# A change to a kernel

A Trainium2 kernel in raw Bass. Each change is traced through the code before it is run; then its result is given, and at the end why.

## The inputs

From the reference program:

~~~python
kernel_name = 'mk_seq_preln_d4_jaxref_r8_3aa8cc'
~~~

The reference program's inputs, by name, type and shape:

~~~text
L0_attn_x: float32 [2, 1024, 128]
L0_attn_gamma_in: float32 [128]
L0_attn_Wq: float32 [128, 1024]
L0_attn_Wk: float32 [128, 1024]
L0_attn_Wv: float32 [128, 1024]
L0_attn_gnn_w: float32 [2, 64, 64]
L0_attn_gnn_b: float32 [2, 64]
L0_attn_lin_w: float32 [64, 64]
L0_attn_lin_b: float32 [64]
L0_attn_Wo: float32 [1024, 128]
L0_attn_gamma_out: float32 [128]
L0_ffn_W1: float32 [128, 512]
L0_ffn_b1: float32 [512]
L0_ffn_quantum_phases: float32 [512]
L0_ffn_quantum_weights_real: float32 [512]
L0_ffn_quantum_weights_imag: float32 [512]
L0_ffn_W2: float32 [512, 128]
L0_ffn_b2: float32 [128]
L1_attn_w_qkv: float32 [192, 128]
L1_attn_w_out: float32 [128, 64]
L1_attn_b_out: float32 [128]
L1_ffn_Wg: float32 [128, 8]
L1_ffn_bg: float32 [8]
L1_ffn_W1: float32 [8, 128, 128]
L1_ffn_b1: float32 [8, 128]
L1_ffn_W2: float32 [8, 128, 128]
L1_ffn_b2: float32 [8, 128]
L2_attn_wg_w: float32 [128, 128]
L2_attn_wg_b: float32 [128]
L2_attn_wq_w: float32 [128, 128]
L2_attn_wq_b: float32 [128]
L2_attn_wk_w: float32 [128, 128]
L2_attn_wk_b: float32 [128]
L2_attn_wv_w: float32 [128, 128]
L2_attn_wv_b: float32 [128]
L2_attn_out_w: float32 [128, 128]
L2_attn_out_b: float32 [128]
L2_ffn_router_w: float32 [8, 128]
L2_ffn_wg: float32 [8, 128, 512]
L2_ffn_wu: float32 [8, 128, 512]
L2_ffn_wd: float32 [8, 512, 128]
L3_attn_W_in: float32 [128, 512]
L3_attn_conv_w: float32 [256, 4]
L3_attn_conv_b: float32 [256]
L3_attn_W_x: float32 [256, 40]
L3_attn_W_dt: float32 [8, 256]
L3_attn_b_dt: float32 [256]
L3_attn_A_log: float32 [256, 16]
L3_attn_D: float32 [256]
L3_attn_W_out: float32 [256, 128]
L3_ffn_gate_w: float32 [8, 128]
L3_ffn_gate_b: float32 [8]
L3_ffn_expert_bias: float32 [8]
L3_ffn_w1: float32 [8, 128, 512]
L3_ffn_b1: float32 [8, 512]
L3_ffn_w2: float32 [8, 512, 128]
L3_ffn_b2: float32 [8, 128]
~~~

## The kernel

This version passes the check below. Parts that the changes do not touch are left out, as marked.

~~~python
from contextlib import ExitStack
import concourse.bass as bass
from concourse import mybir
ALU = mybir.AluOpType
ACT = mybir.ActivationFunctionType
F32 = mybir.dt.float32
F32R = mybir.dt.float32r
BF16 = mybir.dt.bfloat16
I32 = mybir.dt.int32
AX_X = mybir.AxisListType.X
P = 128
NB = 2
SEQ = 1024
TOK = NB * SEQ
TT = TOK // P
ST = SEQ // P
# ... lines 17 to 32 left out
def ln_stats(dve, step, work, src, tiles, waits=None):
    st, mv, ve = work["stats"], work["mv"], work["ve"]
    for t in range(tiles):
        if waits:
            waits(t)
        step.mark(dve.bn_stats(st[:, t, :], src[:, t, :]))
    dve.wait_ge(step.sem, step.n)
    for t in range(tiles):
        step.mark(dve.bn_aggr(mv[:, t, :], st[:, t, :]))
    dve.wait_ge(step.sem, step.n)
    return dve.tensor_scalar(ve[:, 0:tiles], mv[:, 0:tiles, 1], EPS, None, ALU.add)
def ln_rstd(dve, step, work, tiles):
    ve, sd, y, z = work["ve"], work["sd"], work["rstd"], work["newton"]
    step.then_wait(dve, dve.reciprocal(y[:, 0:tiles], sd[:, 0:tiles]))
    step.then_wait(dve, dve.tensor_tensor(z[:, 0:tiles], y[:, 0:tiles], y[:, 0:tiles], ALU.mult))
    step.then_wait(dve, dve.tensor_tensor(z[:, 0:tiles], z[:, 0:tiles], ve[:, 0:tiles], ALU.mult))
    step.then_wait(dve, dve.tensor_scalar(z[:, 0:tiles], z[:, 0:tiles], -0.5, 1.5, ALU.mult, ALU.add))
    step.then_wait(dve, dve.tensor_tensor(y[:, 0:tiles], y[:, 0:tiles], z[:, 0:tiles], ALU.mult))
def ln_work(sb, name, tiles):
    return {
        "stats": sb(name + "_stats", [P, tiles, 6], F32), "mv": sb(name + "_mv", [P, tiles, 2], F32),
        "ve": sb(name + "_ve", [P, tiles], F32), "sd": sb(name + "_sd", [P, tiles], F32),
        "rstd": sb(name + "_rstd", [P, tiles], F32), "newton": sb(name + "_newton", [P, tiles], F32),
# ... lines 56 to 70 left out
def prenorm(nc, name, x, xnT, ident, rounds=1, gamma=None, xn_keep=None, loads=(), gate=None, ahead=()):
    with ExitStack() as ctx:
# ... lines 73 to 75 left out
        bank = [pb(f"turned{n}", [P, 4, P]) for n in range(4)]
# ... lines 77 to 81 left out
        def _(sp):
            for dst, src in loads:
                sp.dma_start(dst[:], src).then_inc(loaded, 16)
            for weights, arrived in ahead:
                for dst, src in weights:
                    sp.dma_start(dst, src).then_inc(arrived, 16)
        @block.vector
        def _(dve):
            step = Count(step_done)
            src = x
            for r in range(rounds):
                ln_stats(dve, step, work, src, TT).then_inc(ve_ready, 1)
                dve.wait_ge(root_ready, r + 1)
                ln_rstd(dve, step, work, TT)
                for t in range(TT):
                    ins = dve.tensor_scalar(xn[:, t, :], src[:, t, :], work["mv"][:, t, 0:1],
# ... lines 98 to 102 left out
                src = xn
# ... lines 104 to 133 left out
def l0_attention(nc, d, x, xnT, ident, norm):
    with ExitStack() as ctx:
# ... lines 136 to 162 left out
        E = sb("E", [P, 2, 36 * P])
        acc = sb("acc", [P, 2, SEQ - P])
# ... lines 165 to 171 left out
        S = sb("S", [P, ST * 2, DH])
        S2 = sb("S2", [P, ST * 2, DH])
        UT = sb("UT", [P, SEQ])
        FT = sb("FT", [P, SEQ])
        AO = sb("AO", [P, ST * 2, DH])
        OT = sb("OT", [P, PAIRS, SEQ])
# ... lines 178 to 185 left out
        agg = [pb(f"agg{n}", [P, 512]) for n in range(2)]
        turn = pb("turn", [P, 4 * P])
        prod = pb("prod", [P, 4 * P])
        pool_step = sem("pool_step")
# ... lines 190 to 197 left out
        acc_done, s_ready, s_read, small_ready = sem("acc_done"), sem("s_ready"), sem("s_read"), sem("small_ready")
        agg1_ready, ut_kept, uturned, ao_done = sem("agg1_ready"), sem("ut_kept"), sem("uturned"), sem("ao_done")
# ... lines 200 to 205 left out
        dve_step, dve_out, y_ready, y_kept = sem("dve_step"), sem("dve_out"), sem("y_ready"), sem("y_kept")
        ve_ready, root_ready = sem("ve_ready"), sem("root_ready")
        ecol = [sum(SEQ - P * k for k in range(jt)) for jt in range(ST)]
        def e_tile(h, jt, it):
            at = ecol[jt] + (it - jt) * P
            return E[:, h, at:at + P]
        def hi(h):
            return slice(h * DH, (h + 1) * DH)
# ... lines 214 to 216 left out
        through = [sum(1 for p in pieces if p[0] <= jt) for jt in range(ST)]
        NMAX = 12
        def pair(r):
            return ring[r][:, :].rearrange("p (h c) -> p h c", c=512)
# ... lines 221 to 240 left out
        def _(sp):
# ... lines 242 to 247 left out
            for b in range(NB):
# ... lines 249 to 251 left out
                if b < NB - 1:
                    weights(slice(0, P), PAIRS * (b + 1))
        @block.gpsimd
        def _(pool):
            pool.memset(one[:, :], 1.0).then_inc(pool_step, 1)
            pool.memset(cap[:, :], 3.0e38).then_inc(pool_step, 1)
            pool.wait_ge(pool_step, 2)
            pool.affine_select(out=cap[:, :], in_=cap[:, :], compare_op=ALU.is_ge, fill=-1.0e38, base=0,
                               pattern=[[1, P]], channel_multiplier=-1).then_inc(pool_step, 1)
            pool.wait_ge(const_in, NCONST)
            def add_bias(src, row):
                return src, gnnb[row][:, :].unsqueeze(1).broadcast_to([P, 4, P])
            def keep_vb(u):
                for c in range(2):
                    pool.wait_ge(v_kept, u * 2 + (c + 1))
                    t = slice(4 * c, 4 * c + 4)
                    pool.tensor_tensor(VB[:, t, :], *add_bias(VH[:, t, :], 0), ALU.add).then_inc(vb_done, 1)
            def body(g, prev, nb):
                wait(pool, s_ready, g)
                for jt in range(1, ST):
                    pool.wait_ge(exp_done, g * NP + through[jt])
                    w = SEQ - P * jt
                    dst = acc[:, :, SEQ - P - w:SEQ - P]
                    if jt == 1:
                        src = E[:, :, P:SEQ]
                    else:
                        src = dst
                        pool.wait_ge(acc_done, g * 7 + (jt - 1))
                    pool.tensor_tensor(dst, src, E[:, :, ecol[jt]:ecol[jt] + w], ALU.add).then_inc(acc_done, 1)
# ... lines 281 to 289 left out
                for c in range(2):
                    pool.wait_ge(gelu1_done, g * 2 + (c + 1))
                    t = slice(4 * c, 4 * c + 4)
                    pool.tensor_tensor(heads8(G, c), F1[:, t, :].rearrange("p a (h w) -> p (a h) w", w=DH),
                                       spread(small[:, 2, 8 * c:8 * c + 8], [P, 8, DH]), ALU.mult).then_inc(own_done, 1)
                for c in range(2):
                    t = slice(4 * c, 4 * c + 4)
# ... lines 297 to 302 left out
        def _(act):
            def keep_hi(src, dst, ready, kept, scale, u):
                act.wait_ge(ready, u + 1)
                act.activation(dst[:, :], src[:, :], ACT.Copy, scale=scale).then_inc(kept, 1)
# ... lines 307 to 309 left out
            def keep_v(u):
                for c in range(2):
# ... lines 312 to 314 left out
                    t = slice(4 * c, 4 * c + 4)
                    act.activation(VH[:, t, :], v[:, :, 0:P], ACT.Copy).then_inc(v_kept, 1)
                    act.activation(VW[:, t, :], v[:, :, P:2 * P], ACT.Copy).then_inc(vw_kept, 1)
            def keep_mrows(u):
                act.wait_ge(mrow_ready, u * 2 + 1)
                act.activation(top[hi(0), :], ring[0][hi(0), :], ACT.Copy, scale=-1.0).then_inc(top_kept, 1)
# ... lines 321 to 333 left out
            def body(g, prev, nb):
                for k in range(NP):
# ... lines 336 to 341 left out
                    at = ecol[jt] + c0
                    act.activation(E[:, :, at:at + n], pair(k % 2)[:, :, 0:n], ACT.Exp).then_inc(exp_done, 1)
                    if k == 9 and nb is not None:
                        keep_comp(g + 1)
                    if k == 10:
                        act.wait_ge(agg1_ready, g * 2 + 1)
                        act.activation(half(UT, 0), agg[0][:, :], ACT.Copy).then_inc(ut_kept, 1)
# ... lines 349 to 354 left out
                act.activation(half(UT, 1), agg[1][:, :], ACT.Copy).then_inc(ut_kept, 1)
# ... lines 356 to 365 left out
                for c in range(2):
# ... lines 367 to 369 left out
                    act.activation(half(UT, c), agg[c][:, :], ACT.Copy).then_inc(u2_kept, 1)
# ... lines 371 to 380 left out
        def _(pe):
            pe.wait_ge(const_in, NCONST)
            pe.wait_ge(cast_done, 4)
            pe.wait_ge(pool_step, 3)
# ... lines 385 to 387 left out
            def project(dst, part, b, ready):
                for c in range(2):
                    mm = pe.matmul(half(dst, c), wp[:, part * P:(part + 1) * P],
# ... lines 391 to 401 left out
            def row_part(u, it, r, c0, c1):
                for h in range(2):
                    mm = pe.matmul(pair(r)[:, h, 0:c1 - c0], QH[hi(h), it * P:(it + 1) * P], KH[hi(h), c0:c1],
                                   start=True, stop=c1 <= it * P)
                if c1 > it * P:
                    for h in range(2):
                        mm = pe.matmul(pair(r)[:, h, it * P - c0:c1 - c0], identb[:, :], mask[:, :], start=False, stop=True)
                mm.then_inc(rowmax_ready, 1)
            def row_scores(u, *tiles):
                for it in tiles:
# ... lines 412 to 435 left out
            def score(u, k):
# ... lines 437 to 442 left out
                keys = slice(jt * P, (jt + 1) * P)
                at = slice(P * jt + c0, P * jt + c0 + n)
                out = pair(k % 2)
                for a, b in ((KH, QH), (KH, QL), (KL, QH)):
                    for h in range(2):
                        pe.matmul(out[:, h, 0:n], a[hi(h), keys], b[hi(h), at], start=a is KH and b is QH, stop=False,
# ... lines 449 to 451 left out
                for h in range(2):
                    mm = pe.matmul(out[:, h, 0:n], part[hi(h), :], top[hi(h), at], start=False, stop=True,
                                   skip_group_check=True)
                mm.then_inc(score_ready, 1)
            def aggregate(feats, jt, c, last=True):
                lo, hi = max(512 * c, P * jt), 512 * (c + 1)
                at = ecol[jt] - P * jt
                for h in range(2):
                    cols = slice(h * DH, (h + 1) * DH)
                    mm = pe.matmul(agg[c][cols, lo - 512 * c:512], feats[:, jt, cols], E[:, h, at + lo:at + hi],
                                   start=(jt == 0), stop=(jt == 4 * c + 3 and last), skip_group_check=True)
                return mm
            def add_own(g, c):
                pe.wait_ge(own_done, g * 2 + (c + 1))
                for t in range(4):
                    at = 8 * c + 2 * t
                    mm = pe.matmul(agg[c][:, t * P:(t + 1) * P], G[:, at:at + 2, :].rearrange("p a w -> p (a w)"), ident[:, :],
# ... lines 469 to 479 left out
            def row_sums(g, prev, *tiles):
                for it in tiles:
# ... lines 482 to 486 left out
                    else:
                        pe.wait_ge(acc_done, g * 7 + it)
                    for h in range(2):
                        src = e_tile(h, 0, 0) if it == 0 else acc[:, h, (it - 1) * P:it * P]
                        mm = pe.matmul(prod[:, 2 * it + h:2 * it + h + 1], src, one[:, :], start=True, stop=True)
                if it == ST - 1:
                    mm.then_inc(s_ready, 1)
            def turn_u(g, prev, c):
                pe.wait_ge(ut_kept, g * 2 + (c + 1))
# ... lines 496 to 501 left out
                for t in range(4):
                    at = (4 * c + t) * P
                    mm = pe.transpose(turn[:, t * P:(t + 1) * P], UT[:, at:at + P], ident[:, :])
                mm.then_inc(uturned, 1)
            def product(l, c, ready):
                for t in range(4):
                    at = (4 * c + t) * P
                    mm = pe.matmul(prod[:, t * P:(t + 1) * P], UT[:, at:at + P], gnn[l][:, :], start=True, stop=True)
                mm.then_inc(ready, 1)
            def product1(g, c):
                pe.wait_ge(ut_kept, g * 2 + (c + 1))
# ... lines 513 to 630 left out
            def last(b):
                pe.wait_ge(ot_kept, 2 * PAIRS * (b + 1))
                for it in range(ST):
                    if it >= 2:
                        pe.wait_ge(y_kept, ST * b + it - 1)
                    for q in range(PAIRS):
                        mm = pe.matmul(agg[it % 2][:, 0:P], OT[:, q, it * P:(it + 1) * P], wo[:, q, :],
                                       start=(q == 0), stop=(q == PAIRS - 1))
                    mm.then_inc(y_ready, 1)
# ... lines 640 to 643 left out
        def _(dve):
            dve.wait_ge(const_in, NCONST)
            dve.wait_ge(pool_step, 3)
# ... lines 647 to 656 left out
            def row_max(u, *tiles):
                for it in tiles:
                    w = (it + 1) * P
                    if it < 4:
                        dve.wait_ge(rowmax_ready, u * NMAX + (it + 1))
                        dve.tensor_reduce(mx[:, :, it], pair(it % 2)[:, :, 0:w], AX_X, ALU.max).then_inc(max_done, 1)
                    else:
                        n = 4 + 2 * (it - 4)
                        dve.wait_ge(rowmax_ready, u * NMAX + (n + 1))
                        dve.tensor_reduce(mx[:, :, it], pair(0)[:, :, :], AX_X, ALU.max).then_inc(max_done, 1)
                        dve.wait_ge(rowmax_ready, u * NMAX + (n + 2))
                        dve.tensor_reduce(mxb[:, :, it - 4], pair(1)[:, :, 0:w - 512], AX_X, ALU.max).then_inc(max_done, 1)
# ... lines 669 to 671 left out
            def keep_mrow(u):
                dve.wait_ge(mrow_ready, u * 2 + 2)
                dve.tensor_scalar(top[hi(1), :], ring[1][hi(1), :], -1.0, None, ALU.mult).then_inc(mrow_kept, 1)
            def own_score(u, jt):
                k = head_piece[jt]
                dve.wait_ge(score_ready, u * NP + (k + 1))
                block = pair(k % 2)[:, :, 0:P]
# ... lines 679 to 682 left out
                for h in range(2):
                    dve.scalar_tensor_tensor(scrap[:, :], pair(k % 2)[:, h, 0:P], 1.0, ident[:, :], ALU.mult, ALU.mult,
# ... lines 685 to 693 left out
            def sums(g):
                step = Count(dve_step, g * UNIT)
                dve.wait_ge(s_ready, g + 1)
# ... lines 697 to 702 left out
                step.then_wait(dve, dve.reciprocal(small[:, 0:2, :], small[:, 0:2, :]))
                dve.tensor_tensor(small[:, 3, :], small[:, 2, :], small[:, 0, :], ALU.mult).then_inc(small_ready, 1)
            def scaled(dst, g, c, ready, done):
                dve.wait_ge(ready, g * 2 + (c + 1))
                dve.tensor_tensor(heads8(dst, c), as_heads(prod), spread(small[:, 0, 8 * c:8 * c + 8], [P, 8, DH]),
# ... lines 708 to 722 left out
            def keep_out(n, at, c):
                dve.wait_ge(ot_ready, n * 2 - (1 - c))
                flat = OT[:, :, :].rearrange("p a b -> p (a b)")
                if isinstance(at, int):
                    dst = OT[:, at - 1, c * 512:(c + 1) * 512]
                else:
                    dst = flat[:, bass.ds(at * SEQ + (c * 512 - SEQ), 512)]
                dve.tensor_scalar(dst, prod[:, :], linb[:, :], None, ALU.add).then_inc(ot_kept, 1)
# ... lines 731 to 772 left out
            def last(b):
# ... lines 774 to 776 left out
                for it in range(ST):
                    dve.wait_ge(y_ready, ST * b + it + 1)
                    dve.tensor_copy(Y[:, it, :], agg[it % 2][:, 0:P]).then_inc(y_kept, 1)
# ... lines 780 to 804 left out
def l0_ffn(nc, d, x, xnT, ident, norm):
    F = d["f0_w1"].shape[1]
    FC = F // P
    with ExitStack() as ctx:
# ... lines 809 to 823 left out
        hid_ready, angle_kept, turns_kept, y_ready = sem("hid_ready"), sem("angle_kept"), sem("turns_kept"), sem("y_ready")
# ... lines 825 to 837 left out
        def _(act):
# ... lines 839 to 852 left out
            def sine(n):
                act.wait_ge(y_ready, n + 1)
# ... lines 855 to 871 left out
        def _(dve):
# ... lines 873 to 878 left out
            def reduce(n):
# ... lines 880 to 886 left out
                dve.tensor_scalar(s, s, PI_IN, -PI_IN, ALU.min, ALU.max).then_inc(y_ready, 1)
# ... lines 888 to 901 left out
                s = x[:, 4 * g:4 * g + 4, :]
                dve.tensor_tensor(s, outp[g % 2][:, :, :], s, ALU.add).then_inc(out_kept, 1)
            for n in range(1, N):
                reduce(n)
                if n % FC == 2 and n > FC:
                    add(n // FC - 1)
            add(3)
        @block.tensor
        def _(pe):
            pe.wait_ge(w_in, 64)
            def down(g):
                if g >= 2:
                    pe.wait_ge(out_kept, g - 1)
                for c in range(FC):
                    pe.wait_ge(act_ready, FC * g + c + 1)
                    for t in range(4):
                        mm = pe.matmul(outp[g % 2][:, t, :], a[:, g % 2, c, t * P:(t + 1) * P], w2[:, c, :],
                                       start=(c == 0 and t == 0), stop=(c == FC - 1), skip_group_check=True)
                mm.then_inc(out_ready, 1)
            def hidden(n):
                g, c = items[n]
                if n >= HIDS:
                    pe.wait_ge(act_ready, n - HIDS + 1)
                pe.matmul(hid[n % HIDS][:, :], w1[:, c * P:(c + 1) * P], xnT[:, g * 512:(g + 1) * 512],
                          start=True, stop=False, skip_group_check=True).then_inc(hid_ready, 1)
            def add_sine(n):
                g, c = items[n]
                pe.wait_ge(sine_done, n + 1)
                pe.wait_ge(angle_kept, n + 1)
                if n == 0:
                    pe.wait_ge(coef_ready, FC)
                pe.matmul(hid[n % HIDS][:, :], diag[:, c, :], y[:, n % WORKS, :], start=False, stop=True,
                          skip_group_check=True).then_inc(sum_ready, 1)
            for n in range(3):
                hidden(n)
            for n in range(N):
                add_sine(n)
                if n + 3 < N:
                    hidden(n + 3)
                if n % FC == 1 and n > FC:
                    down(n // FC - 1)
            down(3)
def l1_attention(nc, d, x, xnT, ident, norm):
    DI = d["a1_out"].shape[0]
    scale = DI ** -0.5
    with ExitStack() as ctx:
        sb, pb, sem = scope(nc, ctx, "l1a")
        wqkv, wout, bout = sb("wqkv", [P, 3 * DI]), sb("wout", [2 * DI, P]), sb("bout", [P, P])
        maskf = sb("maskf", [P, P])
        w_in = sem("w_in")
        norm([(((wqkv[:, :], d["a1_qkv"]), (maskf[:, :], d["cmask"]), (wout[0:DI, :], d["a1_out"]),
                (wout[DI:2 * DI, :], d["a1_out"]), (bout[:, :], d["a1_bout"].partition_broadcast(P))), w_in)])
        mask, identb = sb("mask", [P, P], BF16), sb("identb", [P, P], BF16)
        identr, part = sb("identr", [P, P], F32R), sb("part", [P, P], F32R)
        one = sb("one", [P, 1])
        QH, KH, QL, KL = (sb(n, [P, SEQ], F32R) for n in ("QH", "KH", "QL", "KL"))
        top = sb("top", [P, SEQ], F32R)
        E = sb("E", [P, 2, 36 * P])
        acc = sb("acc", [P, 2, SEQ - P])
        VH = sb("VH", [P, ST, P])
        UT = sb("UT", [P, SEQ])
        mx, mxb = sb("mx", [P, 2, ST], F32R), sb("mxb", [P, 2, ST // 2], F32R)
        rs = sb("rs", [P, 2, ST])
        ring = [pb(f"ring{n}", [P, SEQ]) for n in range(2)]
        agg = [pb(f"agg{n}", [P, 512]) for n in range(2)]
        vp = [pb(f"vp{n}", [P, 512]) for n in range(2)]
        pool_step, cast_done = sem("pool_step"), sem("cast_done")
        q_ready, k_ready, v_ready, v_kept = sem("q_ready"), sem("k_ready"), sem("v_ready"), sem("v_kept")
        q_hi, k_hi, q_lo, k_lo = sem("q_hi"), sem("k_hi"), sem("q_lo"), sem("k_lo")
        rowmax_ready, max_done, max_all = sem("rowmax_ready"), sem("max_done"), sem("max_all")
        mrow_ready, top_kept, mrow_kept = sem("mrow_ready"), sem("top_kept"), sem("mrow_kept")
        score_ready, exp_done, masked, acc_done = sem("score_ready"), sem("exp_done"), sem("masked"), sem("acc_done")
        agg_ready, ut_kept, s_ready, rs_ready = sem("agg_ready"), sem("ut_kept"), sem("s_ready"), sem("rs_ready")
        y_ready, y_added = sem("y_ready"), sem("y_added")
        ecol = [sum(SEQ - P * k for k in range(jt)) for jt in range(ST)]
        pieces = [(jt, c0) for jt in range(ST) for c0 in range(0, SEQ - P * jt, 512)]
        through = [sum(1 for p in pieces if p[0] <= jt) for jt in range(ST)]
        def hi(b):
            return slice(b * DI, (b + 1) * DI)
        def pair(r):
# ... lines 982 to 987 stand in the diff
            pool.memset(one[:, :], 1.0).then_inc(pool_step, 1)
            pool.wait_ge(w_in, 80)
            pool.wait_ge(k_lo, 1)
            pool.tensor_tensor(x[:, :, :], x[:, :, :], bout[:, :].unsqueeze(1).broadcast_to([P, TT, P]),
                               ALU.add).then_inc(pool_step, 1)
            for jt in range(ST):
                pool.wait_ge(exp_done, through[jt])
                for b in range(2):
# ... lines 996 to 1009 stand in the diff
            act.activation(QH[:, :], ring[0][:, :], ACT.Copy, scale=scale).then_inc(q_hi, 1)
            act.wait_ge(k_ready, 1)
            act.activation(KH[:, :], ring[1][:, :], ACT.Copy).then_inc(k_hi, 1)
            for b in range(2):
                act.wait_ge(v_ready, b + 1)
                act.activation(VH[:, :, hi(b)], vp[b][:, :].rearrange("p (t w) -> p t w", w=DI), ACT.Copy).then_inc(v_kept, 1)
            act.wait_ge(mrow_ready, 1)
            act.activation(top[hi(0), :], ring[0][hi(0), :], ACT.Copy, scale=-1.0).then_inc(top_kept, 1)
            for k, (jt, c0) in enumerate(pieces):
                act.wait_ge(score_ready, k + 1)
                n = min(512, SEQ - P * jt - c0)
                at = ecol[jt] + c0
                act.activation(E[:, :, at:at + n], pair(k % 2)[:, :, 0:n], ACT.Exp).then_inc(exp_done, 1)
                if k == 10:
                    act.wait_ge(agg_ready, 1)
                    act.activation(half(UT, 0), agg[0][:, :], ACT.Copy).then_inc(ut_kept, 1)
            act.wait_ge(agg_ready, 2)
            act.activation(half(UT, 1), agg[1][:, :], ACT.Copy).then_inc(ut_kept, 1)
        @block.tensor
        def _(pe):
            pe.wait_ge(w_in, 80)
            def project(dst, at, ready):
                for c in range(2):
                    for b in range(2):
                        mm = pe.matmul(dst[hi(b), c * 512:(c + 1) * 512], wqkv[:, at:at + DI],
                                       xnT[:, b * SEQ + c * 512:b * SEQ + (c + 1) * 512], start=True, stop=True)
                mm.then_inc(ready, 1)
            def values(b):
                for t in range(ST):
                    mm = pe.matmul(vp[b][:, t * DI:(t + 1) * DI], xnT[:, b * SEQ + t * P:b * SEQ + (t + 1) * P],
                                   wqkv[:, 2 * DI:3 * DI], start=True, stop=True)
                mm.then_inc(v_ready, 1)
            def row_part(it, r, c0, c1):
                for b in range(2):
                    mm = pe.matmul(pair(r)[:, b, 0:c1 - c0], QH[hi(b), it * P:(it + 1) * P], KH[hi(b), c0:c1],
                                   start=True, stop=c1 <= it * P)
                if c1 > it * P:
                    for b in range(2):
                        mm = pe.matmul(pair(r)[:, b, it * P - c0:c1 - c0], identb[:, :], mask[:, :], start=False, stop=True)
                mm.then_inc(rowmax_ready, 1)
            def row_scores(it):
                w = (it + 1) * P
                if it < 4:
                    if it == 0:
                        pe.wait_ge(cast_done, 4)
                        pe.wait_ge(q_lo, 1)
                        pe.wait_ge(k_hi, 1)
                    elif it == 1:
                        pe.wait_ge(k_lo, 1)
                    else:
                        pe.wait_ge(max_done, it - 1)
                    row_part(it, it % 2, 0, w)
                else:
                    for r in range(2):
                        pe.wait_ge(max_done, 3 + r if it == 4 else 4 + 2 * (it - 5) + (r + 1))
                        row_part(it, r, 512 * r, min(w, 512 * (r + 1)))
            def score(k):
                jt, c0 = pieces[k]
                if k == 0:
                    pe.wait_ge(top_kept, 1)
                elif k > 1:
                    pe.wait_ge(exp_done, k - 1)
                n = min(512, SEQ - P * jt - c0)
                keys = slice(jt * P, (jt + 1) * P)
                at = slice(P * jt + c0, P * jt + c0 + n)
                out = pair(k % 2)
                for a, q in ((KH, QH), (KH, QL), (KL, QH)):
                    for b in range(2):
                        pe.matmul(out[:, b, 0:n], a[hi(b), keys], q[hi(b), at], start=a is KH and q is QH, stop=False,
                                  skip_group_check=True)
                if k == 0:
                    pe.wait_ge(mrow_kept, 1)
                for b in range(2):
                    mm = pe.matmul(out[:, b, 0:n], part[hi(b), :], top[hi(b), at], start=False, stop=True,
                                   skip_group_check=True)
                mm.then_inc(score_ready, 1)
            def attend(jt):
                pe.wait_ge(exp_done, through[jt])
                pe.wait_ge(masked, 2 * jt + 2)
                for c in range(2):
                    if c == 0 and jt >= 4:
                        continue
                    lo, end = max(512 * c, P * jt), 512 * (c + 1)
                    at = ecol[jt] - P * jt
                    for b in range(2):
                        mm = pe.matmul(agg[c][hi(b), lo - 512 * c:512], VH[:, jt, hi(b)], E[:, b, at + lo:at + end],
                                       start=(jt == 0), stop=(jt == 4 * c + 3), skip_group_check=True)
                    if jt == 4 * c + 3:
                        mm.then_inc(agg_ready, 1)
            def row_sums(*tiles):
                for it in tiles:
                    if it == 0:
                        pe.wait_ge(pool_step, 1)
                        pe.wait_ge(masked, 2)
                    else:
                        pe.wait_ge(acc_done, it)
# ... lines 1106 to 1113 stand in the diff
            row_scores(0)
            row_scores(1)
            values(1)
            for it in range(2, ST):
                row_scores(it)
            pe.wait_ge(max_all, 1)
            for b in range(2):
                for it in range(ST):
                    mm = pe.matmul(ring[b][:, it * P:(it + 1) * P], mx[:, b, it:it + 1].broadcast_to([P, P]),
                                   identr[:, :], start=True, stop=True)
                mm.then_inc(mrow_ready, 1)
            score(0)
            score(1)
            pe.wait_ge(v_kept, 2)
            for jt in range(ST):
                if jt < ST - 1:
                    for k in range(through[jt], through[jt + 1]):
                        score(k)
                if jt == 5:
# ... lines 1133 to 1148 stand in the diff
            dve.wait_ge(pool_step, 1)
            dve.tensor_copy(mask[:, :], maskf[:, :]).then_inc(cast_done, 1)
            dve.tensor_copy(identb[:, :], ident[:, :]).then_inc(cast_done, 1)
            dve.tensor_copy(identr[:, :], ident[:, :]).then_inc(cast_done, 1)
            dve.tensor_scalar(part[:, :], one[:, 0:1].broadcast_to([P, P]), 1.0 / DI, None, ALU.mult).then_inc(cast_done, 1)
            dve.wait_ge(q_hi, 1)
            dve.scalar_tensor_tensor(QL[:, :], ring[0][:, :], scale, QH[:, :], ALU.mult, ALU.subtract).then_inc(q_lo, 1)
            dve.wait_ge(k_hi, 1)
            dve.tensor_tensor(KL[:, :], ring[1][:, :], KH[:, :], ALU.subtract).then_inc(k_lo, 1)
            for it in range(ST):
                w = (it + 1) * P
                if it < 4:
                    dve.wait_ge(rowmax_ready, it + 1)
                    dve.tensor_reduce(mx[:, :, it], pair(it % 2)[:, :, 0:w], AX_X, ALU.max).then_inc(max_done, 1)
                else:
                    n = 4 + 2 * (it - 4)
                    dve.wait_ge(rowmax_ready, n + 1)
                    dve.tensor_reduce(mx[:, :, it], pair(0)[:, :, :], AX_X, ALU.max).then_inc(max_done, 1)
                    dve.wait_ge(rowmax_ready, n + 2)
                    dve.tensor_reduce(mxb[:, :, it - 4], pair(1)[:, :, 0:w - 512], AX_X, ALU.max).then_inc(max_done, 1)
            dve.wait_ge(max_done, 12)
# ... lines 1170 to 1187 stand in the diff
    step.then_wait(dve, dve.tensor_reduce(best, score, AX_X, ALU.max))
    step.then_wait(dve, dve.tensor_tensor(rank, score, spread(best, shape), ALU.is_ge))
    step.then_wait(dve, dve.tensor_tensor(rank, rank, prio, ALU.mult))
    step.then_wait(dve, dve.tensor_reduce(best, rank, AX_X, ALU.max))
    step.then_wait(dve, dve.tensor_tensor(pick, rank, spread(best, shape), ALU.is_equal))
def gate_top1(nc, name, d, keys, x, ident, pick, norm):
    wkey, bkeys, b2key = keys
    with ExitStack() as ctx:
        sb, pb, sem = scope(nc, ctx, name)
        wg, b2 = sb("wg", [P, NE]), sb("b2", [NE, P])
        bias = [sb(f"bias{n}", [P, NE]) for n in range(len(bkeys))]
        prio = sb("prio", [P, NE])
        score, rank, best = sb("score", [P, TT, NE]), sb("rank", [P, TT, NE]), sb("best", [P, TT])
        pickT = sb("pickT", [NE, TT, P])
        lg = pb("lg", [P, TT, NE])
        loads = [(wg, d[wkey]), (b2, d[b2key]), (prio, d["prio"].partition_broadcast(P))]
        norm(loads + [(t, d[k].partition_broadcast(P)) for t, k in zip(bias, bkeys)], (wg, lg))
        pt = [pb(f"pt{n}", [NE, 4, P]) for n in range(2)]
        bb = [pb(f"bb{n}", [P, 4, P]) for n in range(2)]
        dve_step, pick_ready = sem("dve_step"), sem("pick_ready")
        pt_ready, pt_kept, bb_ready, bb_added = sem("pt_ready"), sem("pt_kept"), sem("bb_ready"), sem("bb_added")
        block = ctx.enter_context(nc.Block(no_gpsimd_drain=True))
        @block.tensor
        def _(pe):
            pe.wait_ge(pick_ready, 1)
            for g in range(4):
                if g >= 2:
                    pe.wait_ge(pt_kept, g - 1)
                for t in range(4):
                    mm = pe.transpose(pt[g % 2][:, t, :], pick[:, 4 * g + t, :], ident[:, :])
                mm.then_inc(pt_ready, 1)
                pe.wait_ge(pt_kept, g + 1)
                if g >= 2:
                    pe.wait_ge(bb_added, g - 1)
                for t in range(4):
                    mm = pe.matmul(bb[g % 2][:, t, :], pickT[:, 4 * g + t, :], b2[:, :], start=True, stop=True)
                mm.then_inc(bb_ready, 1)
        @block.scalar
        def _(act):
            for g in range(4):
                act.wait_ge(pt_ready, g + 1)
                act.activation(pickT[:, 4 * g:4 * g + 4, :], pt[g % 2][:, :, :], ACT.Copy).then_inc(pt_kept, 1)
        @block.vector
        def _(dve):
            step = Count(dve_step)
            shape = [P, TT, NE]
            src = lg
            for t in bias:
                step.then_wait(dve, dve.tensor_tensor(score[:, :, :], src[:, :, :],
                                                      t[:, :].unsqueeze(1).broadcast_to(shape), ALU.add))
                src = score
            first_best(dve, step, pick[:, :, :], score[:, :, :], best[:, :], rank[:, :, :],
                       prio[:, :].unsqueeze(1).broadcast_to(shape), shape)
            dve.engine_nop().then_inc(pick_ready, 1)
            for g in range(4):
                dve.wait_ge(bb_ready, g + 1)
                s = x[:, 4 * g:4 * g + 4, :]
                dve.tensor_tensor(s, bb[g % 2][:, :, :], s, ALU.add).then_inc(bb_added, 1)
def dense_weights(nc, ctx, name, d, keys):
    upkeys, b1key, downkey = keys
    F = d[upkeys[0]].shape[1]
    FC = F // P
    sb, pb, sem = scope(nc, ctx, name + "w")
    up = [[sb(f"up{j}_{u}", [P, F]) for u in range(len(upkeys))] for j in range(2)]
    down = [sb(f"down{j}", [P, FC, P]) for j in range(2)]
    b1 = [sb(f"b1_{j}", [P, FC]) for j in range(2)]
    w_in = [sem("w_in0"), sem("w_in1")]
    ahead = []
    for e in range(2):
        rows = slice(e * P, (e + 1) * P)
        first = [(up[e][u][:, :], d[k][rows, :]) for u, k in enumerate(upkeys)]
        first += [(down[e][:, :, :].rearrange("p a b -> p (a b)"), d[downkey][rows, :])]
        if b1key is not None:
            first += [(b1[e][:, :], d[b1key][rows, :])]
        ahead += [(first, w_in[e])]
    return (up, down, b1, w_in), ahead
def experts_dense(nc, name, kind, d, keys, x, xnT, cw, held):
    upkeys, b1key, downkey = keys
    NU = len(upkeys)
    F = d[upkeys[0]].shape[1]
# ... lines 1268 to 1367 left out
def l2_attention(nc, d, x, xnT, ident, norm):
    NH = 16
    W = 3 * P + 1
    with ExitStack() as ctx:
# ... lines 1372 to 1384 left out
        O, OT = sb("O", [P, TT, P]), sb("OT", [P, TT, P])
# ... lines 1386 to 1457 left out
        def _(act):
            act.wait_ge(w_in, 7 * 16)
            for b in range(NB):
# ... lines 1461 to 1463 left out
                s = slice(b * ST, (b + 1) * ST)
# ... lines 1465 to 1474 left out
        def _(dve):
            step = Count(dve_step)
            dve.wait_ge(w_in, 7 * 16)
            for b in range(NB):
                s = slice(b * ST, (b + 1) * ST)
# ... lines 1480 to 1492 left out
                step.then_wait(dve, dve.reciprocal(KGV[:, s, P:2 * P], KGV[:, s, P:2 * P]))
# ... lines 1494 to 1504 left out
            for n in range(TT // 2):
                dve.wait_ge(num_ready, n + 1)
                ps = ring[n % 2][:, 0:2 * (P + NH)].rearrange("p (j w) -> p j w", j=2)
                s = slice(2 * n, 2 * n + 2)
                step.then_wait(dve, dve.tensor_scalar(z[:, s, :], ps[:, :, P:P + NH], 1e-6, None, ALU.add))
                step.then_wait(dve, dve.reciprocal(z[:, s, :], z[:, s, :]))
# ... lines 1511 to 1528 left out
def l2_moe(nc, d, x, xnT, ident, norm):
    with ExitStack() as ctx:
# ... lines 1531 to 1538 left out
        with ExitStack() as early:
# ... lines 1540 to 1542 left out
            lg = early.enter_context(nc.psum_tensor("moe_lg", [P, TT, NE], F32))
# ... lines 1544 to 1547 left out
def route_slots(nc, d, ident, lg, prio, digits, same, pickrow, XR, XS, idx, W, slots, Y, w_in, slots_set, y_set):
    R = P // NE
    DIGITS = 8
    with ExitStack() as ctx:
# ... lines 1552 to 1575 left out
        dve_step, pool_step = sem("dve_step"), sem("pool_step")
# ... lines 1577 to 1579 left out
        def _(sp):
# ... lines 1581 to 1583 left out
            sp.wait_ge(pool_step, 1)
# ... lines 1585 to 1593 left out
        def _(pool):
            step = Count(pool_step)
# ... lines 1596 to 1604 left out
            pool.wait_ge(pool_step, step.n)
# ... lines 1606 to 1637 left out
        def _(dve):
# ... lines 1639 to 1647 left out
            step.then_wait(dve, dve.reciprocal(tot[:, :], tot[:, :]))
# ... lines 1649 to 1656 left out
            step.then_wait(dve, dve.reciprocal(tot[:, :], tot[:, :]))
# ... lines 1658 to 1661 left out
            dve.wait_ge(pool_step, 6)
# ... lines 1663 to 1718 left out
def expert_slots(nc, x, ident, XR, XS, idx, W, slots, Y, w_in, slots_set, y_set):
    FC = 4
    with ExitStack() as ctx:
# ... lines 1722 to 1764 left out
        def _(pe):
# ... lines 1766 to 1774 left out
            def up(e):
                for c in range(FC):
                    n = e * FC + c
                    wait(pe, act_ready, n - 1)
                    cols = slice(e * CAP, (e + 1) * CAP)
# ... lines 1780 to 1782 left out
            def down(e):
                pe.wait_ge(act_ready, (e + 1) * FC)
                for j, s0, s1 in tiles_of(e):
                    if s0 == j * P and j >= 4:
                        pe.wait_ge(out_kept, j - 3)
                    r = slice(s0 - j * P, s1 - j * P)
# ... lines 1789 to 1846 left out
def l3_moe(nc, d, x, xnT, ident, out, norm):
    with ExitStack() as ctx:
# ... lines 1849 to 1860 left out
        with ExitStack() as early:
# ... lines 1862 to 1865 left out
            lg = early.enter_context(nc.psum_tensor("me3_lg", [P, TT, NE], F32))
# ... lines 1867 to 1871 left out
def gate_slots(nc, d, lg, prio, before, bias, b1, XR, XS, idx, eid, pick, b1t, W1, W2, slots, w1_in, w2_in, slots_set):
    with ExitStack() as ctx:
# ... lines 1874 to 1879 left out
        tileno, after, eidf = sb("tileno", [P, TJ]), sb("after", [P, TJ, NE]), sb("eidf", [P, TJ])
# ... lines 1881 to 1885 left out
        dve_step, pool_step, ids_made, blank_ready = sem("dve_step"), sem("pool_step"), sem("ids_made"), sem("blank_ready")
# ... lines 1887 to 1897 left out
        def _(pool):
            step = Count(pool_step)
# ... lines 1900 to 1908 left out
            pool.wait_ge(pool_step, step.n)
# ... lines 1910 to 1913 left out
            pool.wait_ge(pool_step, step.n)
            pool.wait_ge(ids_made, 1)
        @block.tensor
        def _(pe):
            pe.wait_ge(pool_step, 7)
# ... lines 1919 to 1932 left out
        def _(dve):
            step = Count(dve_step)
            shape = [P, TT, NE]
            src = lg
            for t in bias:
                step.then_wait(dve, dve.tensor_tensor(score[:, :, :], src[:, :, :],
                                                      t[:, :].unsqueeze(1).broadcast_to(shape), ALU.add))
                src = score
# ... lines 1941 to 1943 left out
            dve.wait_ge(pool_step, 7)
# ... lines 1945 to 1985 left out
        bank = [pb(f"bank{n}", [P, 4, P]) for n in range(4)]
# ... lines 1987 to 2117 left out
def l3_mixer(nc, d, x, xnT, ident, norm):
    DI = d["m_conv"].shape[0]
    HALF = DI // P
# ... lines 2121 to 2124 left out
    with ExitStack() as ctx:
# ... lines 2126 to 2131 left out
        wout = sb("wout", [P, HALF, P])
        sel1 = sb("sel1", [96, 2 * NS])
        w_in = sem("w_in")
        loads = ((win, "m_win"), (conv, "m_conv3"), (convb, "m_convb"), (wdt8, "m_wx_dt"), (wbc, "m_wx_bc"), (wdt, "m_wdt"),
                 (bdt, "m_bdt"), (A, "m_alog3"), (Dp, "m_D"), (wout, "m_wout"), (sel1, "sel32"))
        NW = 16 * len(loads)
        norm([([(dst[:], d[k]) for dst, k in loads], w_in)])
# ... lines 2139 to 2167 left out
        scanned, summed, y_ready = sem("scanned"), sem("summed"), sem("y_ready")
# ... lines 2169 to 2186 left out
        def _(pe):
# ... lines 2188 to 2249 left out
            for b in range(NB):
                pe.wait_ge(ysum_ready, HALF * (b + 1))
                for g in range(2):
                    for t in range(4):
                        for h in range(HALF):
                            tok = b * SEQ + (4 * g + t) * P
                            mm = pe.matmul(outp[b][:, g * 512 + t * P:g * 512 + (t + 1) * P], XC[:, h, tok:tok + P], wout[:, h, :],
# ... lines 2257 to 2307 left out
        def _(pool):
# ... lines 2309 to 2314 left out
            def finish(b, h):
                s = XC[:, h, b * SEQ:(b + 1) * SEQ]
                pool.wait_ge(ysum_read, HALF * b + h + 1)
                pool.tensor_tensor(s, s, SZ[:, h, b * SEQ:(b + 1) * SEQ], ALU.mult).then_inc(ysum_ready, 1)
            for k in range(PIECES):
# ... lines 2320 to 2327 left out
                if n == 3 and b:
                    finish(b - 1, h)
# ... lines 2330 to 2332 left out
            for h in range(HALF):
                finish(NB - 1, h)
        @block.vector
        def _(dve):
# ... lines 2337 to 2349 left out
            for b in range(NB):
                c = slice(b * SEQ, (b + 1) * SEQ)
# ... lines 2352 to 2354 left out
            for b in range(NB):
                c = slice(b * SEQ, (b + 1) * SEQ)
# ... lines 2357 to 2380 left out
            for h in range(HALF):
                for b in range(NB):
                    c = slice(b * SEQ, (b + 1) * SEQ)
                    dve.tensor_tensor(du_of(h, b), DT[:, h, c], XC[:, h, c], ALU.mult).then_inc(du_ready, 1)
            def finish(b, h):
                s = XC[:, h, b * SEQ:(b + 1) * SEQ]
                dve.wait_ge(summed, HALF * (NS * (b + 1) - 1) + h + 1)
                dve.scalar_tensor_tensor(s, s, Dp[:, h:h + 1], ysum[h][:, :], ALU.mult, ALU.add).then_inc(ysum_read, 1)
            for k in range(PIECES):
# ... lines 2390 to 2393 left out
                for c in range(2):
                    half = slice(c * 512, (c + 1) * 512)
# ... lines 2396 to 2400 left out
                if n == 1 and b:
                    finish(b - 1, h)
# ... lines 2403 to 2408 left out
            for h in range(HALF):
                finish(NB - 1, h)
            for b in range(NB):
                for g in range(2):
                    dve.wait_ge(out_ready, NB * b + g + 1)
                    s = x[:, b * ST + 4 * g:b * ST + 4 * g + 4, :]
                    dve.tensor_tensor(s, outp[b][:, g * 512:(g + 1) * 512].rearrange("p (t w) -> p t w", t=4), s,
                                      ALU.add).then_inc(y_ready, 1)
def more_layouts(a, out):
# ... lines 2418 to 2426 left out
    for h in range(2):
        r = slice(h * DH, (h + 1) * DH)
# ... lines 2429 to 2534 left out
~~~

## The check

Each version is built for the chip and then run in the instruction-level simulator with its race detector on. The run must end, and the outputs must be finite and agree with the reference within bounds. A version can fail by a data race, a semaphore race, a deadlock, NaN or inf, wrong values, a read of memory that it has not written, or a refusal by the build. The simulator fills memory that was never written with NaN and refuses most reads of bytes that still belong to an earlier tile.

## Change 1, to the kernel above

~~~diff
--- before.py
+++ after.py
@@ -982,6 +982,8 @@
             return ring[r][:, :].rearrange("p (h c) -> p h c", c=512)
         def half(t, c):
             return t[:, c * 512:(c + 1) * 512]
+        def out_of(c, b):
+            return pair(1)[:, b, :] if c else (agg[0], vp[1])[b][:, :]
         block = ctx.enter_context(nc.Block(no_gpsimd_drain=True))
         @block.gpsimd
         def _(pool):
@@ -996,14 +998,6 @@
                     tile = E[:, b, ecol[jt]:ecol[jt] + P]
                     pool.affine_select(out=tile, in_=tile, compare_op=ALU.is_ge, fill=0.0, base=0,
                                        pattern=[[1, P]], channel_multiplier=-1).then_inc(masked, 1)
-                if jt:
-                    w = SEQ - P * jt
-                    dst = acc[:, :, P * (jt - 1):SEQ - P]
-                    src = E[:, :, P:SEQ] if jt == 1 else dst
-                    pool.wait_ge(masked, 2 * jt + 2)
-                    if jt > 1:
-                        pool.wait_ge(acc_done, jt - 1)
-                    pool.tensor_tensor(dst, src, E[:, :, ecol[jt]:ecol[jt] + w], ALU.add).then_inc(acc_done, 1)
         @block.scalar
         def _(act):
             act.wait_ge(q_ready, 1)
@@ -1106,8 +1100,16 @@
                     for b in range(2):
                         src = E[:, b, 0:P] if it == 0 else acc[:, b, (it - 1) * P:it * P]
                         mm = pe.matmul(vp[0][:, b * ST + it:b * ST + it + 1], src, one[:, :], start=True, stop=True)
-                if it == ST - 1:
+                if it in (4, ST - 1):
                     mm.then_inc(s_ready, 1)
+            def outputs(c):
+                pe.wait_ge(ut_kept, c + 1)
+                for t in range(4):
+                    for b in range(2):
+                        it = 4 * c + t
+                        mm = pe.matmul(out_of(c, b)[:, t * P:(t + 1) * P], UT[hi(b), it * P:(it + 1) * P], wout[hi(b), :],
+                                       start=True, stop=True)
+                mm.then_inc(y_ready, 1)
             project(ring[0], 0, q_ready)
             project(ring[1], DI, k_ready)
             values(0)
@@ -1133,16 +1135,12 @@
                     row_sums(0, 1, 2)
                 if jt == 6:
                     row_sums(3, 4)
+                if jt == 7:
+                    outputs(0)
                 attend(jt)
+            pe.wait_ge(rs_ready, 1)
             row_sums(5, 6, 7)
-            for c in range(2):
-                pe.wait_ge(ut_kept, c + 1)
-                for t in range(4):
-                    for b in range(2):
-                        it = 4 * c + t
-                        mm = pe.matmul(pair(c)[:, b, t * P:(t + 1) * P], UT[hi(b), it * P:(it + 1) * P], wout[hi(b), :],
-                                       start=True, stop=True)
-                mm.then_inc(y_ready, 1)
+            outputs(1)
         @block.vector
         def _(dve):
             dve.wait_ge(w_in, 80)
@@ -1170,18 +1168,34 @@
             dve.tensor_tensor(mx[:, :, 4:8], mx[:, :, 4:8], mxb[:, :, :], ALU.max).then_inc(max_all, 1)
             dve.wait_ge(mrow_ready, 2)
             dve.tensor_scalar(top[hi(1), :], ring[1][hi(1), :], -1.0, None, ALU.mult).then_inc(mrow_kept, 1)
-            dve.wait_ge(s_ready, 1)
-            dve.reciprocal(rs[:, :, :].rearrange("p a b -> p (a b)"), vp[0][:, 0:2 * ST]).then_inc(rs_ready, 1)
-            dve.wait_ge(rs_ready, 1)
-            dve.wait_ge(pool_step, 2)
-            for c in range(2):
+            def row_total(jt):
+                dst = acc[:, :, P * (jt - 1):SEQ - P]
+                src = E[:, :, P:SEQ] if jt == 1 else dst
+                dve.wait_ge(masked, 2 * jt + 2)
+                if jt > 1:
+                    dve.wait_ge(acc_done, jt - 1)
+                dve.tensor_tensor(dst, src, E[:, :, ecol[jt]:ecol[jt] + SEQ - P * jt], ALU.add).then_inc(acc_done, 1)
+            def inverses(c):
+                tiles = slice(4 * c, 4 * c + 4)
+                dve.wait_ge(s_ready, c + 1)
+                dve.reciprocal(rs[:, :, tiles], vp[0][:, 0:2 * ST].rearrange("p (b t) -> p b t", t=ST)[:, :, tiles]).then_inc(rs_ready, 1)
+            def finish(c):
+                dve.wait_ge(rs_ready, c + 1)
+                dve.wait_ge(pool_step, 2)
                 dve.wait_ge(y_ready, c + 1)
                 for t in range(4):
                     for b in range(2):
                         it = 4 * c + t
                         s = x[:, b * ST + it, :]
-                        dve.scalar_tensor_tensor(s, pair(c)[:, b, t * P:(t + 1) * P], rs[:, b, it:it + 1], s,
+                        dve.scalar_tensor_tensor(s, out_of(c, b)[:, t * P:(t + 1) * P], rs[:, b, it:it + 1], s,
                                                  ALU.mult, ALU.add).then_inc(y_added, 1)
+            for jt in range(1, ST):
+                if jt == 7:
+                    inverses(0)
+                row_total(jt)
+            finish(0)
+            inverses(1)
+            finish(1)
             dve.wait_ge(y_added, 2 * ST)
 NE = 8
 def first_best(dve, step, pick, score, best, rank, prio, shape):
~~~

### Trace

1. The diff, hunk by hunk, all inside `l1_attention`.
- Hunk 1 adds `out_of(c, b)`: `agg[0]` or `vp[1]` for c = 0, `pair(1)[:, b, :]` for c = 1.
- Hunk 2 removes the `acc` adds from GpSimd, with their waits on `masked` and `acc_done`.
- Hunk 3 makes `row_sums` raise `s_ready` at `it` = 4 and 7, and adds `outputs(c)`.
- Hunk 4 calls `outputs(0)` before `attend(7)`, puts `pe.wait_ge(rs_ready, 1)` before `row_sums(5, 6, 7)`, and ends with `outputs(1)`.
- Hunk 5 moves the `acc` adds to VectorE as `row_total`, and splits the reciprocal and the final add into `inverses(c)` and `finish(c)`.

2. Counts. `pieces` holds two pieces for jt = 0 to 3 (widths 1024, 896, 768, 640) and one for jt = 4 to 7, 12 in all. `through` = [2, 4, 6, 8, 9, 10, 11, 12]. Piece 10 is jt = 6, piece 11 is jt = 7. `ecol` = [0, 1024, 1920, 2688, 3328, 3840, 4224, 4480], ending at 4608 = 36·128. Each of `agg[n]` and `vp[n]` is 512 fp32 columns, one bank. Two rings of two banks, two `agg` and two `vp` make 8 banks, unchanged.

3. `row_total`. For jt = 1: `dst` is `acc[:, :, 0:896]`, `src` is `E[:, :, 128:1024]`, the second input is `E[:, :, 1024:1920]`. For jt = 4 it is 384:896 against 3328:3840. For jt = 7 it is 768:896 against 4480:4608. The widths agree. All operands are SBUF and start at partition 0.
Are the `E` reads ordered? `dve.wait_ge(masked, 2 * jt + 2)` follows GpSimd's `pool.wait_ge(exp_done, through[jt])`, so all pieces of that jt are written and masked. The read of the previous sum is closed by `dve.wait_ge(acc_done, jt - 1)`. Only VectorE raises `acc_done` now, to 7.
Does PE read a column block still being added to? `row_sums(it)` reads `acc[:, b, (it-1)*P:it*P]` after `acc_done >= it`. Later adds start at column `P*it`, past that block.

4. The removed GpSimd block. The waits that go are `masked >= 2*jt+2` and `acc_done >= jt-1`. They guarded only the add. The remaining `affine_select` calls each work on their own tile behind `exp_done`, so they lose nothing.

5. Can the new order deadlock? PE trips: jt = 5 issues `score(10)`, `row_sums(0, 1, 2)`, `attend(5)`. jt = 6 issues `score(11)`, `row_sums(3, 4)`, `attend(6)`. jt = 7 issues `outputs(0)`, `attend(7)`.
- `row_sums(4)` needs `acc_done >= 4`, so `masked >= 10`, so `exp_done >= 9`; piece 8 was scored at jt = 3.
- `outputs(0)` needs `ut_kept >= 1`. ScalarE gives it after exp of piece 10 and `agg_ready >= 1`, raised by `attend(3)`.
- VectorE's `inverses(0)` needs `s_ready >= 1`, raised at jt = 6. Before it, `row_total(6)` needs `exp_done >= 11`, from `score(10)`.
- PE's `rs_ready >= 1` comes from `inverses(0)`. `row_sums(7)` needs `acc_done >= 7`; `row_total(7)` needs `exp_done >= 12`, from `score(11)`, and sits before `finish(0)`.
- `finish(0)` needs `y_ready >= 1` from `outputs(0)`, already issued.
- `outputs(1)` needs `ut_kept >= 2`, after `agg_ready >= 2` from `attend(7)`.
Every wait points to earlier work, so no cycle forms.

6. Semaphore totals. `s_ready` reaches 2, `rs_ready` 2, `y_ready` 2, `y_added` 16 = `2 * ST`. Each has a single incrementing engine. The Trainium skill, "TensorE: Matmul & The Clock Gate", states that matmuls start and end in program order, so an increment on the last matmul of a group covers the group.

7. Bank `vp[0]`, first half. Tiles 0 to 4 write columns `b*8 + it`. `inverses(0)` reads columns 0:4 and 8:12, all written before `s_ready` = 1. Could PE write the bank during that read? Its next write there is `row_sums(5, 6, 7)`, held by `pe.wait_ge(rs_ready, 1)`. The Trainium skill, "PSUM — Partial Sum Buffer", warns that different columns of one bank still collide, and this wait is what prevents it. `start=True` clears bits only, and each column is a single matmul, so earlier sums keep their data.
Second half: `inverses(1)` reads columns 4:8 and 12:16 after `s_ready >= 2`, and PE writes `vp[0]` no more. The rearranged view is [128, 2, 4] against `rs[:, :, tiles]`, also [128, 2, 4].

8. `outputs(0)` into `agg[0]`. The last PE write was `attend(3)`; later trips skip it through `if c == 0 and jt >= 4`. The last reader is ScalarE's copy into `half(UT, 0)`, which raises `ut_kept` to 1, the value PE waits for. That same wait covers the `UT` columns 0:512 it reads.

9. `outputs(0)` into `vp[1]`. `values(1)` wrote it, and ScalarE read it into `VH`; `pe.wait_ge(v_kept, 2)` stands before the jt loop. Each matmul writes 128 partitions by 128 columns, and t = 0 to 3 fills 0:512.
With DI = 64, b = 0 reads partitions 0:64 and b = 1 reads 64:128, two row tiles. The PSUM page forbids different row tiles in one bank at once. Here b = 0 goes to `agg[0]` and b = 1 to `vp[1]`, separate banks.
Does `attend(7)`, issued right after, share a bank with them? It writes `agg[1]` only, since c = 0 is skipped.

10. `finish(0)` beside PE and ScalarE. VectorE reads `agg[0]` and `vp[1]` after `y_ready >= 1`. Meanwhile PE may write `agg[1]`, `vp[0]` and `ring[1]`, and ScalarE may read `ring[1]` or `agg[1]`. None of these is `agg[0]` or `vp[1]`. Each instruction has one PSUM tensor input; `rs` and `x` are SBUF. The pointer scalar `rs[:, b, it:it+1]` is read after `dve.wait_ge(rs_ready, c + 1)`. GpSimd's bias add on `x` is covered by `dve.wait_ge(pool_step, 2)`. The 16 adds touch distinct tiles `b*8 + it`.

11. `outputs(1)` into `ring[1]`. Its last reader is exp of piece 11, `pair(11 % 2)`. `attend(7)` waits `exp_done >= 12` before its matmuls, and `outputs(1)` comes later on PE. VectorE's read of `ring[1]` for `top` was closed by `mrow_kept` in `score(0)`. b = 0 and b = 1 land in the two banks of the ring. `finish(1)` reads only after `y_ready >= 2`.

12. Neighbours on VectorE. `inverses(0)` touches `vp[0]` and `rs`, `row_total(7)` touches `acc` and `E`: disjoint. `inverses(1)` writes `rs[:, :, 4:8]` with no wait on the `finish(0)` instructions, which read `rs[:, b, 0:4]`. Per partition the reads are elements 0 to 3 and 8 to 11, the writes 4 to 7 and 12 to 15. The bytes interleave but do not overlap.

13. Values. Tile `it` of batch b still receives the product of `UT` and `wout` times `rs[:, b, it]`, added to `x`. The `acc` sums use the same operands in the same order in fp32.

14. Weighing. No race, cycle, unwritten read or illegal operand turned up. The riskiest new access is `inverses(0)` reading bank `vp[0]` between two groups of PE writes, closed by `dve.wait_ge(s_ready, c + 1)` and `pe.wait_ge(rs_ready, 1)`. Next is the reuse of `agg[0]`, closed by `pe.wait_ge(ut_kept, c + 1)`. The version should pass.

Verdict before the run: it passes the check (chance of passing: 88 in 100).

### Result

The version passed the check. It also gave the right result on a Trainium2 chip.

## Why change 1 passed

A near version failed with a data race:

~~~text
PsumBankConflict: PSUM bank conflict (core 0): PE WRITE(l1a_vp0) and the earlier DVE READ(l1a_vp0) both use PSUM bank 6, partitions 0-31, and nothing orders them: the earlier instruction is DVE instruction #1343 and engine PE is only synchronized with DVE instructions through #1340.
Prior Instruction I-6134 : DVE Reciprocal wait:S[l1a_s_ready]>=1 out=[dt.float32@l1a_rs_set:[[16, 128], [8, 2], [1, 4]]] in=[dt.float32@l1a_vp0_set:[[512, 128], [8, 2], [1, 4]]]  update:S[l1a_rs_ready]++1
[cut]
~~~

From that version to this one:

~~~diff
--- before.py
+++ after.py
@@ -1139,4 +1139,5 @@
                     outputs(0)
                 attend(jt)
+            pe.wait_ge(rs_ready, 1)
             row_sums(5, 6, 7)
             outputs(1)
@@ -1175,8 +1176,9 @@
                     dve.wait_ge(acc_done, jt - 1)
                 dve.tensor_tensor(dst, src, E[:, :, ecol[jt]:ecol[jt] + SEQ - P * jt], ALU.add).then_inc(acc_done, 1)
-            def finish(c):
+            def inverses(c):
                 tiles = slice(4 * c, 4 * c + 4)
                 dve.wait_ge(s_ready, c + 1)
                 dve.reciprocal(rs[:, :, tiles], vp[0][:, 0:2 * ST].rearrange("p (b t) -> p b t", t=ST)[:, :, tiles]).then_inc(rs_ready, 1)
+            def finish(c):
                 dve.wait_ge(rs_ready, c + 1)
                 dve.wait_ge(pool_step, 2)
@@ -1189,7 +1191,10 @@
                                                  ALU.mult, ALU.add).then_inc(y_added, 1)
             for jt in range(1, ST):
+                if jt == 7:
+                    inverses(0)
                 row_total(jt)
-            for c in range(2):
-                finish(c)
+            finish(0)
+            inverses(1)
+            finish(1)
             dve.wait_ge(y_added, 2 * ST)
 NE = 8
~~~

The easiest place to break is bank `vp[0]`. It holds the row sums as single columns, and the change has VectorE read the first half while PE still owes tiles 5 to 7 to the same bank. The Trainium skill, "PSUM — Partial Sum Buffer", states the rule: two engines in one bank and quadrant collide even on different columns.

In the near version the reciprocal sat inside `finish(c)`, after every `row_total`, and `row_sums(5, 6, 7)` had no wait on `rs_ready`. PE's waits on VectorE there are `acc_done >= 5`, 6 and 7, all raised by `row_total` adds that come before the reciprocal. This fits the message: PE is synchronized through #1340 and the read is #1343. The read is the `Reciprocal` waiting on `s_ready >= 1`. The PE write is cut from the message, but the code fixes it: after the matmul that raises `s_ready` to 1, the only PE writes to `vp[0]` are those of `row_sums(5, 6, 7)`.

`pe.wait_ge(rs_ready, 1)` before `row_sums(5, 6, 7)` holds those writes until the reciprocal completes. The move of `inverses(0)` ahead of `row_total(7)` does not order the bank; it only runs the reciprocal earlier: `if jt == 7: inverses(0)` runs it once `s_ready` = 1 arrives from `row_sums(3, 4)`, which PE issues before the wait, so no cycle forms. `inverses(1)` reads after `s_ready >= 2`, when PE has finished with the bank.

The trace in hindsight. Step 7 decided it: it named the read of `vp[0]` between two groups of PE writes, applied the bank rule, and closed it with `pe.wait_ge(rs_ready, 1)`, the line the near version lacks. Step 14 ranked that access first.

Step 5 says piece 8 "was scored at jt = 3"; `range(through[3], through[4])` is k = 8, which holds. One clause of step 10 is false, without effect on the verdict: ScalarE cannot still read `ring[1]` during `finish(0)`, because `row_total(7)` comes first on VectorE and waits for `masked >= 16`, which follows `exp_done >= 12`.

Step 9 took DI = 64 from the shapes rather than a printed value; `vp[b][:, t * DI:(t + 1) * DI]` over 8 tiles in 512 columns supports it. The pass, in the simulator and on the chip, settles the reuse of `agg[0]` and `vp[1]` for this run.

To carry over. When a change lets VectorE read part of a PSUM bank early while PE still has columns of that bank to write, check for a wait on the reader's completion before PE's next write there; disjoint columns do not help. Then confirm that the reader's own wait is raised by PE work issued before that new wait.
